# A change to a kernel

A Trainium2 kernel in raw Bass. Each change is traced through the code before it is run; then its result is given, and at the end why.

## The inputs

From the reference program:

~~~python
kernel_name = 'mk_vit_tower_d2_tok_img768_r4_787efd'
~~~

The reference program's inputs, by name, type and shape:

~~~text
x: float32 [64, 64, 64, 3]
L0_tok_W: float32 [768, 192]
L0_tok_b: float32 [192]
L0_tok_pos_emb: float32 [16, 192]
L0_attn_W_qkv: float32 [192, 576]
L0_attn_b_qkv: float32 [576]
L0_ffn_phi: float32 [4, 256, 192]
L0_ffn_w1: float32 [4, 192, 768]
L0_ffn_b1: float32 [4, 768]
L0_ffn_w2: float32 [4, 768, 192]
L0_ffn_b2: float32 [4, 192]
L1_attn_qA: float32 [192, 48]
L1_attn_qB: float32 [48, 192]
L1_attn_kA: float32 [192, 48]
L1_attn_kB: float32 [48, 192]
L1_attn_vA: float32 [192, 48]
L1_attn_vB: float32 [48, 192]
L1_attn_o_w: float32 [192, 192]
L1_ffn_Wg: float32 [192, 4]
L1_ffn_bg: float32 [4]
L1_ffn_Wge: float32 [4, 192, 8]
L1_ffn_bge: float32 [4, 8]
L1_ffn_W1: float32 [32, 192, 768]
L1_ffn_b1: float32 [32, 768]
L1_ffn_W2: float32 [32, 768, 192]
L1_ffn_b2: float32 [32, 192]
~~~

## The kernel

This version passes the check below. Parts that the changes do not touch are left out, as marked.

~~~python
import numpy as np
import concourse.bass as bass
from concourse import mybir
from contextlib import ExitStack
F32 = mybir.dt.float32
BF16 = mybir.dt.bfloat16
U32 = mybir.dt.uint32
I32 = mybir.dt.int32
ACT = mybir.ActivationFunctionType
ALU = mybir.AluOpType
AX = mybir.AxisListType
P = 128
IMAGES, PATCHES, D = 64, 16, 192
TOKENS = IMAGES * PATCHES
TILES = TOKENS // P
TILE_IMAGES = P // PATCHES
KD, NKD = 96, 2
# ... lines 18 to 20 left out
SLOT_E, SLOTS, HID = 4, 256, 768
ALL_SLOTS = SLOT_E * SLOTS
SLOT_CHUNKS = ALL_SLOTS // P
HC = HID // P
HALF = HID // 2
PAIRS = ((0, 0), (0, 1), (0, 2), (1, 0), (1, 1), (2, 0))
PROWS = len(PAIRS) * PATCHES
BROWS = PROWS + 3
G1, E1 = 4, 8
EXPERTS = G1 * E1
TOPK = 4
MOE_TILES = (TOPK * TOKENS + EXPERTS * (P - 1)) // P
LANE_BITS = 7
class Chain:
    def __init__(self, eng, sem, base=0, turn=None):
        self.eng, self.sem, self.base, self.n, self.turn = eng, sem, base, 0, turn
    def after(self, ins):
        self.n += 1
        ins.then_inc(self.sem, 1)
        self.eng.wait_ge(self.sem, self.base + self.n)
        if self.turn is not None:
            self.eng.sem_inc(self.turn, 1)
class Scope(ExitStack):
# ... lines 44 to 47 left out
    def sb(self, name, shape, dt=F32):
        return self.enter_context(self.nc.sbuf_tensor(f"{self.stage}_{name}", shape, dt))
    def ps(self, name, shape, dt=F32):
        return self.enter_context(self.nc.psum_tensor(f"{self.stage}_{name}", shape, dt))
    def sem(self, name):
        sem = self.nc.alloc_semaphore(f"{self.stage}_{name}")
        Scope.ended.append(sem)
        return sem
# ... lines 56 to 62 left out
def embed(nc, g, xT, tokW, pos_rows, tok_b_rows):
    with Scope(nc, "emb") as s:
# ... lines 65 to 69 left out
        w_in = [s.sem(f"w_in{j}") for j in range(PATCH_CHUNKS)]
        rows_in, bias_ready, acc_ready, h_done = (s.sem(n) for n in ("rows_in", "bias_ready", "acc_ready", "h_done"))
        block = s.block()
        @block.sync
        def _(sp):
# ... lines 75 to 77 left out
            sp.dma_start(g.phi[:], g.d_phi).then_inc(g.phi_in, 16)
            sp.dma_start(g.w1[:], g.d_w1).then_inc(g.w1_in, 16)
        @block.scalar
        def _(act):
            act.dma_start(pos[:], pos_rows).then_inc(rows_in, 16)
            act.dma_start(tokb[:], tok_b_rows).then_inc(rows_in, 16)
            act.dma_start(g.ident[:], g.d_ident).then_inc(g.ident_in, 16)
            act.dma_start(g.w2[:], g.d_w2).then_inc(g.w2_in, 16)
        @block.tensor
        def _(pe):
            for j in range(PATCH_CHUNKS):
                pe.wait_ge(w_in[j], 32)
                for i in range(TILES):
                    mm = pe.matmul(acc[i][:, 0:D], x_sb[:, j, i * P:(i + 1) * P], w_sb[:, j, :],
                                   start=(j == 0), stop=(j == PATCH_CHUNKS - 1))
                    if j == PATCH_CHUNKS - 1:
                        mm.then_inc(acc_ready, 1)
        @block.vector
        def _(dve):
            dve.wait_ge(rows_in, 32)
            dve.tensor_tensor(pos[:], pos[:], tokb[:], ALU.add).then_inc(bias_ready, 1)
            dve.wait_ge(bias_ready, 1)
            for i in range(TILES):
                dve.wait_ge(acc_ready, i + 1)
                dve.tensor_tensor(g.h[:, i, :], acc[i][:, 0:D], pos[:], ALU.add).then_inc(h_done, 1)
            dve.wait_ge(h_done, TILES)
def layernorm(nc, g, stage, banks=None, loads=(), loaded=None):
    with Scope(nc, stage) as s:
# ... lines 106 to 108 left out
        psT = banks or [s.ps(f"psT{i}", [P, 512]) for i in range(TILES // 2)]
        stats_ready, mv_ready, step, var_ready, sd_ready, xn_ready, t_ready, xnT_done = (
            s.sem(n) for n in ("stats_ready", "mv_ready", "step", "var_ready", "sd_ready", "xn_ready", "t_ready", "xnT_done"))
        block = s.block()
        @block.sync
        def _(sp):
            for dst, src in loads:
                sp.dma_start(dst, src).then_inc(loaded, 16)
        @block.vector
        def _(dve):
            c = Chain(dve, step)
# ... lines 120 to 125 left out
            dve.tensor_scalar(ve[:], mv[:, :, 1], EPS, None, ALU.add).then_inc(var_ready, 1)
            dve.wait_ge(sd_ready, 1)
            c.after(dve.reciprocal(r[:], sd[:]))
            c.after(dve.tensor_tensor(t[:], r[:], r[:], ALU.mult))
            c.after(dve.tensor_tensor(t[:], t[:], ve[:], ALU.mult))
            c.after(dve.tensor_scalar(t[:], t[:], -0.5, 1.5, ALU.mult, ALU.add))
            c.after(dve.tensor_tensor(r[:], r[:], t[:], ALU.mult))
            c.after(dve.scalar_tensor_tensor(nmr[:], mv[:, :, 0], -1.0, r[:], ALU.mult, ALU.mult))
            for i in range(TILES):
                dve.tensor_scalar(g.xn[:, i, :], g.h[:, i, :], r[:, i:i + 1], nmr[:, i:i + 1],
                                  ALU.mult, ALU.add).then_inc(xn_ready, 1)
        @block.tensor
        def _(pe):
            pe.wait_ge(g.ident_in, 16)
            for i in range(TILES):
                pe.wait_ge(xn_ready, i + 1)
                for k in range(NKD):
                    at = (i % 2 * NKD + k) * P
                    tr = pe.transpose(psT[i // 2][0:KD, at:at + P], g.xn[:, i, k * KD:(k + 1) * KD], g.ident[:])
                tr.then_inc(t_ready, 1)
        @block.scalar
        def _(act):
            act.wait_ge(var_ready, 1)
            act.activation(sd[:], ve[:], ACT.Sqrt).then_inc(sd_ready, 1)
            for j in range(TILES // 2):
                act.wait_ge(t_ready, 2 * j + 2)
                for k in range(NKD):
                    src = psT[j][0:KD, :].rearrange("p (i k c) -> p i k c", i=2, k=NKD)[:, :, k, :]
                    dst = g.xnT[:, k, 2 * j * P:(2 * j + 2) * P].rearrange("p (i c) -> p i c", i=2)
                    act.activation(dst, src, ACT.Copy).then_inc(xnT_done, 1)
HEADS_U = 6
KEYS_DEEP = 3
class Attend:
    def __init__(self, s, g, units, scale, rows, heads_per_group):
        self.s, self.g, self.units, self.scale = s, g, units, scale
# ... lines 161 to 165 left out
        self.nmax, self.rsum, self.rinv = (s.sb(n, [P, 2, HEADS_U]) for n in ("nmax", "rsum", "rinv"))
        self.prob = s.sb("prob", [P, 2, HEADS_U, P])
        self.probT = s.sb("probT", [P, 2, HEADS_U, P])
        self.sc = [s.ps(f"sc{i}", [P, 2, 512]) for i in range(2)]
        self.pt = [s.ps(f"pt{i}", [P, 512]) for i in range(2)]
        self.av = [s.ps(f"av{i}", [P, 512]) for i in range(2)]
        (self.km_pool, self.km_dve, self.sc_ready, self.max_raw, self.max_ready, self.exp_done, self.rinv_ready,
         self.pt_ready, self.ptc_act, self.ptc_dve, self.av_ready, self.av_done) = (
            s.sem(n) for n in ("km_pool", "km_dve", "sc_ready", "max_raw", "max_ready", "exp_done", "rinv_ready",
                               "pt_ready", "ptc_act", "ptc_dve", "av_ready", "av_done"))
    def scores(self, pe, u, operands):
# ... lines 177 to 180 left out
        for b in range(2):
            q, k = operands(u, b)
            mm = pe.matmul(self.sc[u % 2][:, b, 0:3 * P], q, k, start=True, stop=True)
        mm.then_inc(self.sc_ready, 1)
    def transposes(self, pe, u):
# ... lines 186 to 188 left out
        for hd in range(HEADS_U):
            tr = pe.transpose(self.pt[hd // 4][:, (hd % 4) * P:(hd % 4 + 1) * P], self.prob[:, u % 2, hd, :], self.g.ident[:])
        tr.then_inc(self.pt_ready, 1)
# ... lines 192 to 196 left out
    def exps(self, act, u, heads):
# ... lines 198 to 202 left out
        for hd in heads:
            act.activation(self.prob[:, u % 2, hd, :], self.sc[u % 2][:, hd // 3, (hd % 3) * P:(hd % 3 + 1) * P], ACT.Exp,
                           bias=self.nmax[:, u % 2, hd:hd + 1], scale=self.scale,
                           accum_out=self.rsum[:, u % 2, hd:hd + 1]).then_inc(self.exp_done, 1)
    def leave_act(self, act, u):
# ... lines 208 to 210 left out
        act.activation(self.probT[:, u % 2, 0:4, :], self.pt[0][:].rearrange("p (h c) -> p h c", h=4), ACT.Copy
# ... lines 212 to 218 left out
    def maximum(self, dve, u):
# ... lines 220 to 223 left out
        dve.tensor_reduce(self.nmax[:, b, :].rearrange("p (a h) -> p a h", a=2),
                          self.sc[b][:, :, 0:3 * P].rearrange("p a (h c) -> p a h c", h=3), AX.X, ALU.max, negate=True
                          ).then_inc(self.max_raw, 1)
        dve.wait_ge(self.max_raw, u + 1)
        dve.tensor_scalar(self.nmax[:, b, :], self.nmax[:, b, :], self.scale, None, ALU.mult).then_inc(self.max_ready, 1)
    def inverse(self, dve, u):
        dve.wait_ge(self.exp_done, HEADS_U * (u + 1))
        dve.reciprocal(self.rinv[:, u % 2, :], self.rsum[:, u % 2, :]).then_inc(self.rinv_ready, 1)
        dve.wait_ge(self.rinv_ready, u + 1)
def attention0(nc, g, a):
    DH, GH = 16, 6
    KM = KD + TILE_IMAGES
    UNITS = 2 * TILES
    with Scope(nc, "at0") as s:
        w = s.sb("w", [KD, NKD, 3 * D])
        bias = s.sb("bias", [KD, 4])
# ... lines 240 to 242 left out
        w_in, qk_ready, qk_done, v_ready, v_done, step = (
            s.sem(n) for n in ("w_in", "qk_ready", "qk_done", "v_ready", "v_done", "step"))
        banks = [t.sc[0][:, 0], t.sc[0][:, 1], t.sc[1][:, 0], t.sc[1][:, 1], t.pt[0][:], t.pt[1][:], t.av[0][:], t.av[1][:]]
        loads = [(w[:], a["wqkv"]), (bias[:], a["bqk"]), (bv[:], a["bv_rows"]), (t.hm[:], a["head_mask0"])]
        loads += [(t.qT[KD:KM, b, :], a["mask_q"][0:TILE_IMAGES]) for b in range(2)]
        loads += [(t.kTm[KD:KM, b, :, :], a["mask_k"][0:TILE_IMAGES]) for b in range(KEYS_DEEP)]
        layernorm(nc, g, "ln0", banks[0:4], loads, w_in)
        block = s.block()
        def keys(eng, u, heads, sem):
# ... lines 252 to 254 left out
            for hd in heads:
                op = eng.tensor_scalar(t.kTm[0:KD, u % KEYS_DEEP, hd, :], t.kT[:, grp, i * P:(i + 1) * P],
                                       t.hm[:, hd:hd + 1], None, ALU.mult)
            op.then_inc(sem, 1)
        @block.tensor
        def _(pe):
            pe.wait_ge(w_in, 16 * len(loads))
            for n in range(8):
                part, half = n // 2, n % 2
                for k in range(NKD):
                    mm = pe.matmul(banks[n][0:KD, :], w[:, k, part * KD:(part + 1) * KD],
                                   g.xnT[:, k, half * 512:(half + 1) * 512], start=(k == 0), stop=(k == NKD - 1))
                mm.then_inc(qk_ready, 1)
            for i in range(TILES):
                pe.wait_ge(qk_done, i + 1)
                for k in range(NKD):
                    mm = pe.matmul(banks[i][:, 0:D], g.xnT[:, k, i * P:(i + 1) * P], w[:, k, 2 * D:3 * D],
                                   start=(k == 0), stop=(k == NKD - 1))
                mm.then_inc(v_ready, 1)
# ... lines 274 to 276 left out
            def values(u):
                i, grp = u // 2, u % 2
                t.wait_values(pe, u)
                for hd in range(GH):
                    at = (grp * GH + hd) * DH
                    mm = pe.matmul(t.av[u % 2][:, hd * DH:(hd + 1) * DH], t.probT[:, u % 2, hd, :], t.v[:, i, at:at + DH],
                                   start=True, stop=True)
                mm.then_inc(t.av_ready, 1)
# ... lines 285 to 296 left out
        def _(act):
            act.wait_ge(w_in, 16 * len(loads))
            for n in range(8):
# ... lines 300 to 302 left out
                act.activation(dst, banks[n][0:KD, :], ACT.Identity, bias=bias[:, part:part + 1]).then_inc(qk_done, 1)
# ... lines 304 to 317 left out
        def _(dve):
            c = Chain(dve, step)
            dve.wait_ge(w_in, 16 * len(loads))
            for i in range(TILES):
                dve.wait_ge(v_ready, i + 1)
                dve.tensor_tensor(t.v[:, i, :], banks[i][:, 0:D], bv[:], ALU.add).then_inc(v_done, 1)
            def finish(u):
# ... lines 325 to 327 left out
                dve.tensor_tensor(o[:, u % 2, :].rearrange("p (h d) -> p h d", h=GH),
                                  t.av[u % 2][:, 0:GH * DH].rearrange("p (h d) -> p h d", h=GH),
                                  t.rinv[:, u % 2, :].unsqueeze(2).to_broadcast([P, GH, DH]), ALU.mult).then_inc(t.av_done, 1)
                dve.wait_ge(t.av_done, u + 1)
                c.after(dve.tensor_tensor(hs, hs, o[:, u % 2, :], ALU.add))
# ... lines 333 to 347 left out
def attention1(nc, g, a):
    DH, GH, RANK = 32, 3, 48
    KM = KD + TILE_IMAGES + PATCHES
    UNITS = TILES
    with Scope(nc, "at1") as s:
        wa = s.sb("wa", [KD, NKD, 3, RANK])
        wb = s.sb("wb", [RANK, 3, D])
        wr = s.sb("wr", [RANK, 2, D])
        ow = s.sb("ow", [KD, NKD, D])
# ... lines 357 to 361 left out
        w_in, rot_ready, low_ready, low_done, qk_ready, cs_done, rope_done, v_ready, v_done, oT_ready, o_ready, prob_ready, step = (
            s.sem(n) for n in ("w_in", "rot_ready", "low_ready", "low_done", "qk_ready", "cs_done", "rope_done", "v_ready",
                               "v_done", "oT_ready", "o_ready", "prob_ready", "step"))
# ... lines 365 to 372 left out
        def keys(eng, u, heads, sem):
            if u >= KEYS_DEEP:
                eng.wait_ge(t.sc_ready, u - KEYS_DEEP + 1)
            for j in heads:
                op = eng.tensor_scalar(t.kTm[0:KD, u % KEYS_DEEP].rearrange("p (g h) c -> p g h c", g=2)[:, :, j, :],
                                       t.kT[:, :, u * P:(u + 1) * P], t.hm[:, j:j + 1], None, ALU.mult)
            op.then_inc(sem, 1)
        parts = [(x, grp, half) for x in range(2) for grp in range(2) for half in range(2)]
        @block.tensor
        def _(pe):
            pe.wait_ge(w_in, 16 * len(loads))
            for n in range(6):
                x, half = n // 2, n % 2
                for k in range(NKD):
                    mm = pe.matmul(banks[n][0:RANK, :], wa[:, k, x, :], g.xnT[:, k, half * 512:(half + 1) * 512],
                                   start=(k == 0), stop=(k == NKD - 1))
                mm.then_inc(low_ready, 1)
            pe.wait_ge(rot_ready, 4)
            for n, (x, grp, half) in enumerate(parts):
# ... lines 392 to 394 left out
                for r, m in enumerate((wb, wr)):
                    mm = pe.matmul(banks[2 * (n % 4) + r][0:KD, :], m[:, x, grp * KD:(grp + 1) * KD],
                                   low[:, x, half * 512:(half + 1) * 512], start=True, stop=True)
                mm.then_inc(qk_ready, 1)
# ... lines 399 to 403 left out
            def values(u):
                t.wait_values(pe, u)
                for hd in range(HEADS_U):
                    grp, j = hd // GH, hd % GH
                    mm = pe.matmul(t.av[u % 2][j * DH:(j + 1) * DH, grp * P:(grp + 1) * P], t.v[:, u, hd * DH:(hd + 1) * DH],
                                   t.probT[:, u % 2, hd, :], start=True, stop=True)
                mm.then_inc(t.av_ready, 1)
            def project(u):
                pe.wait_ge(oT_ready, u + 1)
                for k in range(NKD):
                    mm = pe.matmul(t.av[u % 2][:, 256:256 + D], oT[:, u % 2, k, :], ow[:, k, :],
                                   start=(k == 0), stop=(k == NKD - 1))
                mm.then_inc(o_ready, 1)
# ... lines 417 to 432 left out
        def _(act):
            for n in range(6):
                x, half = n // 2, n % 2
                act.wait_ge(low_ready, n + 1)
                act.activation(low[:, x, half * 512:(half + 1) * 512], banks[n][0:RANK, :], ACT.Copy).then_inc(low_done, 1)
            def leave_values(u):
# ... lines 439 to 441 left out
                act.activation(oT[:, u % 2, :, :], t.av[u % 2][0:KD, 0:2 * P].rearrange("p (g c) -> p g c", g=2), ACT.Copy
                               ).then_inc(oT_ready, 1)
            t.exps(act, 0, range(HEADS_U))
            for u in range(UNITS):
                if u >= 2:
                    leave_values(u - 2)
                if u + 1 < UNITS:
                    t.exps(act, u + 1, range(HEADS_U // 2))
                t.leave_act(act, u)
                if u + 1 < UNITS:
                    t.exps(act, u + 1, range(HEADS_U // 2, HEADS_U))
            leave_values(UNITS - 2)
            leave_values(UNITS - 1)
        @block.gpsimd
        def _(pool):
            pool.wait_ge(rope_done, len(parts))
            pool.wait_ge(w_in, 16 * len(loads))
            for u in range(UNITS):
                keys(pool, u, (0,), t.km_pool)
        @block.vector
        def _(dve):
            c = Chain(dve, step)
            dve.wait_ge(w_in, 16 * len(loads))
            for x in range(2):
                src = wb[:, x, :].rearrange("p (h r d) -> p h r d", h=HEADS_U, r=2)
                dst = wr[:, x, :].rearrange("p (h r d) -> p h r d", h=HEADS_U, r=2)
                dve.tensor_scalar(dst[:, :, 0, :], src[:, :, 1, :], -1.0, None, ALU.mult).then_inc(rot_ready, 1)
                dve.tensor_copy(dst[:, :, 1, :], src[:, :, 0, :]).then_inc(rot_ready, 1)
            for n, (x, grp, half) in enumerate(parts):
                dst = (t.qT[0:KD] if x == 0 else t.kT[:])[:, grp, half * 512:(half + 1) * 512]
                dve.wait_ge(qk_ready, n + 1)
                if n >= 2:
                    dve.wait_ge(rope_done, n - 1)
                dve.tensor_tensor(rope[:, n % 2, 0, :], banks[2 * (n % 4)][0:KD, :], cosT[:], ALU.mult).then_inc(cs_done, 1)
                dve.tensor_tensor(rope[:, n % 2, 1, :], banks[2 * (n % 4) + 1][0:KD, :], sinT[:], ALU.mult).then_inc(cs_done, 1)
                dve.wait_ge(cs_done, 2 * n + 2)
                dve.tensor_tensor(dst, rope[:, n % 2, 0, :], rope[:, n % 2, 1, :], ALU.add).then_inc(rope_done, 1)
            for i in range(TILES):
                dve.wait_ge(v_ready, i + 1)
                dve.tensor_copy(t.v[:, i, :], banks[i][:, 0:D]).then_inc(v_done, 1)
            def finish(u):
                dve.wait_ge(o_ready, u + 1)
                dve.tensor_tensor(g.h[:, u, :], g.h[:, u, :], t.av[u % 2][:, 256:256 + D], ALU.add).then_inc(t.av_done, 1)
            dve.wait_ge(rope_done, len(parts))
            for u in range(KEYS_DEEP):
                keys(dve, u, (1, 2), t.km_dve)
            t.maximum(dve, 0)
            t.maximum(dve, 1)
            for u in range(UNITS):
                if u + KEYS_DEEP < UNITS:
                    keys(dve, u + KEYS_DEEP, (1, 2), t.km_dve)
                t.inverse(dve, u)
                dve.tensor_tensor(t.prob[:, u % 2], t.prob[:, u % 2], t.rinv[:, u % 2, :].unsqueeze(2).to_broadcast([P, HEADS_U, P]),
                                  ALU.mult).then_inc(prob_ready, 1)
                if u + 2 < UNITS:
                    t.maximum(dve, u + 2)
                t.leave_dve(dve, u)
                if u >= 2:
                    finish(u - 2)
            finish(UNITS - 2)
            finish(UNITS - 1)
            dve.wait_ge(t.av_done, UNITS)
def slot_weights(nc, g, CT, Dn, zn):
# ... lines 505 to 596 stand in the diff
    with Scope(nc, "hid") as s:
        gp = s.sb("gp", [P, 2, 3, WIDE], BF16)
        rest = s.sb("rest", [P, 2, HID])
        b1f = s.sb("b1f", [P, 2, WIDE // P])
        bp = s.sb("bp", [P, 3, WIDE // P], BF16)
        gps = [s.ps(f"gps{i}", [P, 2, 512]) for i in range(4)]
        b_in, step, g_ready, one, rest1, two, three, b_done, g_out = (
            s.sem(n) for n in ("b_in", "step", "g_ready", "one", "rest1", "two", "three", "b_done", "g_out"))
        out_done = [s.sem(f"out_done{i}") for i in range(2)]
        block = s.block()
        steps = [(i, e) for i in range(TILES) for e in range(SLOT_E)]
        @block.sync
        def _(sp):
            sp.dma_start(b1f[:, 0, :], b1).then_inc(b_in, 16)
            for i in range(TILES):
                sp.wait_ge(three, SLOT_E * (i + 1))
                for k in range(3):
                    sp.dma_start(g_dram[k, i * P:(i + 1) * P, :], gp[:, i % 2, k, :]).then_inc(out_done[i % 2], 16)
            sp.wait_ge(b_done, 1)
            sp.dma_start(b_dram.rearrange("k (p c) -> p k c", p=P), bp[:]).then_inc(g_out, 16)
            sp.wait_ge(g_out, 16)
            for k in range(2):
                sp.wait_ge(out_done[k], 48 * TILES // 2)
        @block.tensor
        def _(pe):
            pe.wait_ge(g.w1_in, 16)
            for n, (i, e) in enumerate(steps):
                if n >= 4:
                    pe.wait_ge(rest1, n - 3)
                for half in range(2):
                    for k in range(NKD):
                        at = e * HID + half * HALF
                        mm = pe.matmul(gps[n % 4][:, half, 0:HALF], g.xnT[:, k, i * P:(i + 1) * P],
                                       g.w1[:, k, at:at + HALF], start=(k == 0), stop=(k == NKD - 1))
                mm.then_inc(g_ready, 1)
        def piece(buf, k, e):
            return gp[:, buf, k, e * HID:(e + 1) * HID].rearrange("p (a c) -> p a c", a=2)
        def halves(x):
            return x.rearrange("p (a c) -> p a c", a=2)
        @block.scalar
        def _(act):
            def second(n):
                i, e = steps[n]
                act.wait_ge(rest1, n + 1)
                act.activation(piece(i % 2, 1, e), halves(rest[:, n % 2, :]), ACT.Copy).then_inc(two, 1)
            for n, (i, e) in enumerate(steps):
                act.wait_ge(g_ready, n + 1)
                if i >= 2:
                    act.wait_ge(out_done[i % 2], 48 * (i // 2))
                act.activation(piece(i % 2, 0, e), gps[n % 4][:, :, 0:HALF], ACT.Copy).then_inc(one, 1)
                if n >= 1:
                    second(n - 1)
            second(len(steps) - 1)
        @block.vector
        def _(dve):
            c = Chain(dve, step)
            dve.wait_ge(b_in, 16)
            c.after(dve.tensor_copy(bp[:, 0, :], b1f[:, 0, :]))
            c.after(dve.tensor_tensor(b1f[:, 1, :], b1f[:, 0, :], bp[:, 0, :], ALU.subtract))
            c.after(dve.tensor_copy(bp[:, 1, :], b1f[:, 1, :]))
            dve.tensor_tensor(bp[:, 2, :], b1f[:, 1, :], bp[:, 1, :], ALU.subtract).then_inc(b_done, 1)
            def third(n):
                i, e = steps[n]
                dve.wait_ge(two, n + 1)
                dve.tensor_tensor(piece(i % 2, 2, e), halves(rest[:, n % 2, :]), piece(i % 2, 1, e), ALU.subtract).then_inc(three, 1)
            for n, (i, e) in enumerate(steps):
# ... lines 663 to 665 left out
                dve.tensor_tensor(halves(rest[:, n % 2, :]), gps[n % 4][:, :, 0:HALF], piece(i % 2, 0, e), ALU.subtract).then_inc(rest1, 1)
# ... lines 667 to 669 left out
def slot_experts(nc, g, CT, Dn, zn, b2_rows, g_dram, b_dram):
    TP = TILE_IMAGES // 2
    with Scope(nc, "sle") as s:
        G = s.sb("G", [BROWS, 2, SLOT_E * HID], BF16)
        dp = s.sb("dp", [P, 2, SLOT_CHUNKS, BROWS], BF16)
        rest = s.sb("rest", [P, 2, SLOT_CHUNKS, PATCHES])
        dT = s.sb("dT", [BROWS, 2, ALL_SLOTS], BF16)
        cw = s.sb("cw", [P, 2, SLOT_CHUNKS, 2 * PATCHES])
        H = s.sb("H", [P, 8, HID])
        U = s.sb("U", [P, HID])
        UT = s.sb("UT", [P, HC, SLOT_E, TILE_IMAGES, PATCHES])
        b2 = s.sb("b2", [P, SLOT_E, D])
        acc = s.sb("acc", [P, D])
        identb = s.sb("identb", [P, P], BF16)
        hp = [s.ps(f"hp{i}", [P, 2, 512]) for i in range(2)]
        up = s.ps("up", [P, 2, 512])
        dps = s.ps("dps", [P, 1024], BF16)
        tps = s.ps("tps", [P, 512])
        b_in, consts, identb_ready, turn, step, pstep, pieces_ready, cw_ready, dps_ready, dT_ready, hid_ready, gelu_done, mix_done, \
            u_ready, ut_ready, ut_done, y_ready, y_done = (s.sem(n) for n in (
                "b_in", "consts", "identb_ready", "turn", "step", "pstep", "pieces_ready", "cw_ready", "dps_ready", "dT_ready", "hid_ready",
                "gelu_done", "mix_done", "u_ready", "ut_ready", "ut_done", "y_ready", "y_done"))
        g_in = [s.sem(f"g_in{i}") for i in range(2)]
# ... lines 693 to 706 left out
        def _(sp):
# ... lines 708 to 710 left out
            def pair(r, prev, first, j, tile):
                for p in range(2):
# ... lines 713 to 716 left out
                    for k, copies in ((0, 3), (1, 2), (2, 1)):
                        src = g_dram[k, bass.ds(n * PATCHES, PATCHES), :]
                        for c in range(copies):
                            sp.dma_start(G[row:row + PATCHES, p, :], src).then_inc(g_in[p], 16)
                            row += PATCHES
            program(sp, pair)
        @block.gpsimd
        def _(pool):
# ... lines 725 to 727 left out
            def pieces(n, p, first, image):
# ... lines 729 to 732 left out
                q = PATCHES
                src = Dn[:, :, bass.ds(image * PATCHES, PATCHES)]
                d = dp[:, p]
                c.after(pool.tensor_copy(d[:, :, 0:q], src))
                c.after(pool.tensor_tensor(rest[:, p], src, d[:, :, 0:q], ALU.subtract))
                c.after(pool.tensor_copy(d[:, :, q:2 * q], rest[:, p]))
                c.after(pool.tensor_tensor(d[:, :, 2 * q:3 * q], rest[:, p], d[:, :, q:2 * q], ALU.subtract))
                c.after(pool.tensor_copy(d[:, :, 3 * q:5 * q], d[:, :, 0:2 * q]))
                pool.tensor_copy(d[:, :, 5 * q:6 * q], d[:, :, 0:q]).then_inc(pieces_ready, 1)
            def pair(r, prev, first, j, tile):
                for p in range(2):
# ... lines 744 to 748 left out
                    pool.tensor_copy(cw[:, p, :, p * PATCHES:(p + 1) * PATCHES], CT[:, :, bass.ds(n * PATCHES, PATCHES)]).then_inc(cw_ready, 1)
            program(pool, pair)
            pieces(IMAGES, 0, False, IMAGES - 1)
        @block.tensor
        def _(pe):
# ... lines 754 to 756 left out
            def transpose_pieces(n, p, chunks):
                if chunks[0] == 0:
                    pe.wait_ge(pieces_ready, n + 1)
                    pe.wait_ge(dT_ready, n)
                for c in chunks:
                    tr = pe.transpose(dps[0:BROWS, c * P:(c + 1) * P], dp[:, p, c, :], identb[:])
                if chunks[-1] == SLOT_CHUNKS - 1:
                    tr.then_inc(dps_ready, 1)
            def mix(n, p, r, grp, half):
                pe.wait_ge(gelu_done, 8 * n + 4 * grp + 4)
                if half == 0 and grp == 0:
                    pe.wait_ge(cw_ready, n + 1)
                if p == 0 and grp == 0 and not (isinstance(r, int) and r == 0):
                    pe.wait_ge(u_ready, 2 * r - 1 + half)
                for e in range(SLOT_E):
                    mm = pe.matmul(up[32 * e:32 * e + 32, half, 0:HALF], cw[:, p, 2 * e + grp, :],
                                   H[:, 4 * grp + e, half * HALF:(half + 1) * HALF],
                                   start=(p == 0 and grp == 0), stop=(p == 1 and grp == 1))
                mm.then_inc(mix_done, 1)
            def transpose_u(r, part):
                pe.wait_ge(u_ready, 2 * r + part + 1)
                pe.wait_ge(ut_done, 2 * r + part + 1)
                for c in range(3):
                    at = (3 * part + c) * P
                    tr = pe.transpose(tps[:, c * P:(c + 1) * P], U[:, at:at + P], g.ident[:])
                tr.then_inc(ut_ready, 1)
            def down(t):
                pe.wait_ge(ut_done, 2 * TP * (t + 1) + 1)
                for e in range(SLOT_E):
                    for c in range(HC):
                        mm = pe.matmul(tps[:, 0:D], UT[:, c, e, :, :], g.w2[:, e * HC + c, :],
                                       start=(e == 0 and c == 0), stop=(e == SLOT_E - 1 and c == HC - 1))
                mm.then_inc(y_ready, 1)
            def pair(r, prev, first, j, tile):
                for p in range(2):
                    n = 2 * r + p
                    start = first and p == 0
                    if start:
                        transpose_pieces(0, 0, range(SLOT_CHUNKS))
                    pe.wait_ge(dT_ready, n + 1)
                    pe.wait_ge(g_in[p], 96 * r + 96)
                    for q in range(SLOT_CHUNKS):
# ... lines 799 to 801 left out
                        for half in range(2):
                            at = (c // 2) * HID + half * HALF
                            mm = pe.matmul(hp[q % 2][:, half, 0:HALF], dT[:, p, c * P:(c + 1) * P],
                                           G[:, p, at:at + HALF], start=True, stop=True)
                        mm.then_inc(hid_ready, 1)
# ... lines 807 to 820 left out
            for grp, half in sum(BEFORE, []):
                mix(IMAGES - 1, 1, IMAGES // 2 - 1, grp, half)
            transpose_u(IMAGES // 2 - 1, 0)
            transpose_u(IMAGES // 2 - 1, 1)
            down(TILES - 1)
        @block.scalar
        def _(act):
            def pair(r, prev, first, j, tile):
                for p in range(2):
                    n = 2 * r + p
                    for q in range(SLOT_CHUNKS):
# ... lines 832 to 839 left out
        def _(dve):
            dve.tensor_copy(identb[:], g.ident[:]).then_inc(identb_ready, 1)
# ... lines 842 to 849 left out
            def leave_ut(r, part, j):
                dve.wait_ge(ut_ready, 2 * r + part + 1)
                dve.tensor_copy(UT[:, 3 * part:3 * part + 3, :, bass.ds(2 * j, 2), :],
                                tps[:, 0:3 * P].rearrange("p (c e o n) -> p c e o n", c=3, e=SLOT_E, n=PATCHES)).then_inc(ut_done, 1)
            def finish(t):
                c = Chain(dve, step, base=FIN * t)
                dve.wait_ge(y_ready, t + 1)
                ht = g.h[:, bass.ds(t, 1), :].rearrange("p o d -> p (o d)")
                dve.tensor_tensor(acc[:], tps[:, 0:D], ht, ALU.add).then_inc(y_done, 1)
                dve.wait_ge(y_done, t + 1)
                for e in range(SLOT_E):
                    op = dve.scalar_tensor_tensor(acc[:] if e < SLOT_E - 1 else ht, b2[:, e, :],
                                                  zn[:, bass.ds(t, 1), e:e + 1].rearrange("p o e -> p (o e)"),
                                                  acc[:], ALU.mult, ALU.add)
                    if e < SLOT_E - 1:
                        c.after(op)
                op.then_inc(step, 1)
# ... lines 867 to 882 left out
            for half in range(2):
                leave_u(IMAGES // 2 - 1, half)
            for part in range(2):
                leave_ut(IMAGES // 2 - 1, part, TP - 1)
            finish(TILES - 1)
            dve.wait_ge(step, FIN * TILES)
def soft_moe(nc, g, a):
    with Scope(nc, "smoe") as s:
        CT = s.sb("CT", [P, SLOT_CHUNKS, TOKENS])
        Dn = s.sb("Dn", [P, SLOT_CHUNKS, TOKENS])
        zn = s.sb("zn", [P, TILES, SLOT_E])
        g_dram = nc.dram_tensor("g_pieces", (3, TOKENS, SLOT_E * HID), BF16).ap()
        b_dram = nc.dram_tensor("b_pieces", (3, SLOT_E * HID), BF16).ap()
        slot_weights(nc, g, CT, Dn, zn)
        hidden_pieces(nc, g, a["b1"], g_dram, b_dram)
        slot_experts(nc, g, CT, Dn, zn, a["b2_rows"], g_dram, b_dram)
class Globals:
    pass
def route(nc, g, a, rt, xn_dram):
    SETS = TILES * G1 + TILES
    LOWEST = float(np.finfo(np.float32).min)
    with Scope(nc, "rte") as s:
        wg = s.sb("wg", [KD, NKD, G1 + EXPERTS])
# ... lines 906 to 918 left out
        lg = s.sb("lg", [P, TILES, G1 + EXPERTS])
# ... lines 920 to 928 left out
        both = s.sb("both", [P, SETS, E1])
# ... lines 930 to 936 left out
        ps_lg, ps_pos, ps_cnt, ps_row = (s.ps(n, [P, 512]) for n in ("ps_lg", "ps_pos", "ps_cnt", "ps_row"))
        val_ready, mask_ready = s.sem("val_ready"), s.sem("mask_ready")
        c_in, lg_ready, ones_ready, diff_ready, exp_ready, sel_ready, pos_ready, in_ready, step = (
            s.sem(n) for n in ("c_in", "lg_ready", "ones_ready", "diff_ready", "exp_ready", "sel_ready", "pos_ready",
                               "in_ready", "step"))
        xn_out, row_ready, owner_ready, owner_out, slot_done = (
            s.sem(n) for n in ("xn_out", "row_ready", "owner_ready", "owner_out", "slot_done"))
# ... lines 944 to 954 left out
        def _(pe):
            pe.wait_ge(c_in, 16 * len(loads))
            for i in range(TILES):
                for k in range(NKD):
                    mm = pe.matmul(ps_lg[:, i * 36:(i + 1) * 36], g.xnT[:, k, i * P:(i + 1) * P], wg[:, k, :],
                                   start=(k == 0), stop=(k == NKD - 1))
            mm.then_inc(lg_ready, 1)
# ... lines 962 to 967 left out
            pe.matmul(ps_cnt[0:1, P:P + MOE_TILES], owner[:], g.ident[:, 0:MOE_TILES], start=True, stop=True).then_inc(owner_out, 1)
            for n in range(TILES * TOPK):
                if n % (TILES * TOPK // 4) == 0:
                    pe.wait_ge(in_ready, 3 * (n // (TILES * TOPK // 4) + 1))
                mm = pe.matmul(ps_row[:, 0:2 * MOE_TILES], in_lane[:, n, :], row_in[:, n].rearrange("p a t -> p (a t)"), start=(n == 0), stop=(n == TILES * TOPK - 1))
            mm.then_inc(row_ready, 1)
        @block.scalar
        def _(act):
            act.wait_ge(diff_ready, 1)
            act.activation(ev[:], ev[:], ACT.Exp).then_inc(exp_ready, 1)
        @block.vector
        def _(dve):
            c = Chain(dve, step)
# ... lines 981 to 983 left out
            dve.wait_ge(lg_ready, 1)
            c.after(dve.tensor_tensor(lg[:], ps_lg[:, 0:TILES * 36].rearrange("p (i n) -> p i n", i=TILES),
                                      bg[:].unsqueeze(1).to_broadcast([P, TILES, 36]), ALU.add))
            GROUPS = TILES * G1
            dve.tensor_copy(val[:, GROUPS:, 0:G1], lg[:, :, 0:G1]).then_inc(val_ready, 1)
            dve.tensor_copy(val[:, 0:GROUPS].rearrange("p (i g) e -> p i (g e)", g=G1), lg[:, :, G1:]).then_inc(val_ready, 1)
            dve.wait_ge(val_ready, 2)
            wide = lambda x: x.unsqueeze(2).to_broadcast([P, SETS, E1])
            for n in range(2):
                c.after(dve.tensor_reduce(best[:, n], val[:], AX.X, ALU.max))
                c.after(dve.tensor_tensor(equal[:], val[:], wide(best[:, n]), ALU.is_equal))
                c.after(dve.tensor_tensor(equal[:], equal[:], order[:].unsqueeze(1).to_broadcast([P, SETS, E1]), ALU.mult))
                c.after(dve.tensor_reduce(top[:], equal[:], AX.X, ALU.max))
                c.after(dve.tensor_tensor(took[:, n], equal[:], wide(top[:]), ALU.is_equal))
                if n == 0:
                    c.after(dve.scalar_tensor_tensor(val[:], took[:, 0], LOWEST, val[:], ALU.mult, ALU.add))
            dve.tensor_tensor(ev[:], best[:, 1], best[:, 0], ALU.subtract).then_inc(diff_ready, 1)
            c.after(dve.tensor_tensor(both[:], took[:, 0], took[:, 1], ALU.add))
            groups = lambda x: x[:, GROUPS:, 0:G1].unsqueeze(3).to_broadcast([P, TILES, G1, E1])
            experts = lambda x: x[:, 0:GROUPS].rearrange("p (i g) e -> p i g e", g=G1)
            split = lambda x: x.rearrange("p i (g e) -> p i g e", g=G1)
            c.after(dve.tensor_tensor(split(sel[:]), experts(both), groups(both), ALU.mult))
            c.after(dve.memset(cum[:, 0, :], 0.0))
            for i in range(TILES):
                op = dve.tensor_tensor(cum[:, i + 1, :], cum[:, i, :], sel[:, i, :], ALU.add)
# ... lines 1009 to 1011 left out
            for k in range(TOPK):
                dve.tensor_tensor(split(mask[:, k]), experts(took[:, k % 2]), groups(took[:, k // 2]), ALU.mult).then_inc(mask_ready, 1)
            dve.wait_ge(exp_ready, 1)
            c.after(dve.tensor_scalar(share[:, 0], ev[:], 1.0, None, ALU.add))
            c.after(dve.reciprocal(share[:, 0], share[:, 0]))
            c.after(dve.tensor_tensor(share[:, 1], ev[:], share[:, 0], ALU.mult))
            for n in range(2):
                c.after(dve.tensor_tensor(part[:, n], took[:, n, GROUPS:, 0:G1].unsqueeze(1).to_broadcast([P, 2, TILES, G1]),
                                          share[:, :, 0:GROUPS].rearrange("p b (i g) -> p b i g", g=G1), ALU.mult))
            c.after(dve.tensor_reduce(gate[:].rearrange("p a b i -> p (a b i)"), part[:].rearrange("p a b i g -> p (a b i) g"), AX.X, ALU.add))
            for n in range(2):
                c.after(dve.tensor_tensor(rt.gate[:, :, 2 * n:2 * n + 2].rearrange("p i b -> p b i"), gate[:, n],
                                          share[:, n, GROUPS:].unsqueeze(1).to_broadcast([P, 2, TILES]), ALU.mult))
# ... lines 1025 to 1029 left out
            c.after(dve.tensor_tensor(over, cnt[:].unsqueeze(2).to_broadcast([P, EXPERTS, TILES]),
                                      steps[:].unsqueeze(1).to_broadcast([P, EXPERTS, TILES]), ALU.is_gt))
# ... lines 1032 to 1037 left out
            dve.tensor_reduce(owner[:], incl[:], AX.X, ALU.add).then_inc(owner_ready, 1)
# ... lines 1039 to 1050 left out
            for n in range(0, TILES * TOPK, quarter):
# ... lines 1052 to 1055 left out
                dve.tensor_tensor(row_in[:, at, 0], in_tile[:, at], wide(row_tile, MOE_TILES), ALU.mult).then_inc(in_ready, 1)
                dve.tensor_tensor(row_in[:, at, 1], in_tile[:, at], wide(row_lane, MOE_TILES), ALU.mult).then_inc(in_ready, 1)
# ... lines 1058 to 1068 left out
def expert_tiles(nc, g, a, rt, xn_dram, y_dram):
    DEEP = 3
    ROUNDS = MOE_TILES // DEEP
    with Scope(nc, "ext") as s:
# ... lines 1073 to 1083 left out
        xi_ready, yi_ready, xp_ready, xT_done, hid_ready, gelu_done, y_ready, y_done, consts, turn = (
            s.sem(n) for n in ("xi_ready", "yi_ready", "xp_ready", "xT_done", "hid_ready", "gelu_done", "y_ready",
                               "y_done", "consts", "turn"))
        w1_in, w2_in, x_in, y_out = ([s.sem(f"{n}{i}") for i in range(DEEP)] for n in ("w1_in", "w2_in", "x_in", "y_out"))
# ... lines 1088 to 1110 left out
        def _(pe):
            pe.wait_ge(consts, 2)
            def transpose_x(t, p, r):
# ... lines 1114 to 1116 left out
                for k in range(NKD):
                    tr = pe.transpose(xp[0:KD, k * P:(k + 1) * P], x[:, p, k * KD:(k + 1) * KD], g.ident[:])
                tr.then_inc(xp_ready, 1)
            def up(t, p, r, first):
# ... lines 1121 to 1124 left out
                for c in range(HC):
                    for k in range(NKD):
                        rows = KD + k
                        mm = pe.matmul(hp[p][:, c // 3, (c % 3) * P:(c % 3 + 1) * P], w1[0:rows, p, k, c * P:(c + 1) * P],
                                       xT[0:rows, p, k, :], start=(k == 0), stop=(k == NKD - 1))
                mm.then_inc(hid_ready, 1)
# ... lines 1131 to 1138 left out
            def tile(t, p, r, first, last):
                if first and p == 0:
                    transpose_x(0, 0, 0)
                if not (last and p == DEEP - 1):
                    transpose_x(t + 1, (p + 1) % DEEP, r + (p + 1) // DEEP)
                up(t, p, r, first)
                if not (first and p == 0):
                    down(t - 1, (p - 1) % DEEP, r + (p - 1) // DEEP)
# ... lines 1147 to 1157 left out
        def _(dve):
# ... lines 1159 to 1162 left out
            def leave_x(t, p, first):
# ... lines 1164 to 1166 left out
                dve.tensor_copy(xT[0:KD, p], xp[0:KD, 0:2 * P].rearrange("p (k c) -> p k c", k=NKD)).then_inc(xT_done, 1)
# ... lines 1168 to 1173 left out
            def tile(t, p, r, first, last):
                if first and p == 0:
                    for q in range(DEEP):
                        index(0, q, q)
                    leave_x(0, 0, True)
                if not (last and p == DEEP - 1):
                    leave_x(t + 1, (p + 1) % DEEP, first and p + 1 < DEEP)
                if not last:
                    dve.wait_ge(x_in[p], 16 * r + 16)
                    index(0, t + DEEP, p)
                if not (first and p == 0):
                    leave_y(t - 1, (p - 1) % DEEP, r + (p - 1) // DEEP, first)
# ... lines 1186 to 1202 left out
            def tile(t, p, r, first, last):
                if not last:
                    pool.wait_ge(xp_ready, t + 1)
                    gather(t + DEEP, p)
                if not (first and p == 0):
                    scatter(t - 1, (p - 1) % DEEP, r + (p - 1) // DEEP, first and p == 1)
# ... lines 1209 to 1215 left out
def combine(nc, g, rt, y_dram, out):
    with Scope(nc, "cmb") as s:
        rows = s.sb("rows", [P, TILES, TOPK, D])
        row_in = [s.sem(f"row_in{i}") for i in range(TILES)]
        h_step = [s.sem(f"h_step{i}") for i in range(TILES)]
# ... lines 1221 to 1229 left out
        def _(dve):
            for i in range(0, TILES, 2):
                dve.wait_ge(row_in[i], 16)
                dve.wait_ge(row_in[i + 1], 16)
                for k in range(TOPK):
                    for j in (i, i + 1):
                        if k > 0:
                            dve.wait_ge(h_step[j], k)
                        dve.scalar_tensor_tensor(g.h[:, j, :], rows[:, j, k, :], rt.gate[:, j, k:k + 1], g.h[:, j, :],
                                                 ALU.mult, ALU.add).then_inc(h_step[j], 1)
# ... lines 1240 to 1258 left out
def build(nc, a, out, upto=99, dump=None):
    Scope.ended = []
    with Scope(nc, "vit") as s:
# ... lines 1262 to 1264 left out
        g.xnT = s.sb("xnT", [KD, NKD, TOKENS])
        g.ident = s.sb("ident", [P, P])
        g.phi = s.sb("phi", [KD, NKD, ALL_SLOTS])
# ... lines 1268 to 1285 left out
        def _(sp):
            sp.dma_start(out.rearrange("(i p) d -> p i d", p=P), g.h[:]).then_inc(g.out_done, 16)
            sp.wait_ge(g.out_done, 16)
            for sem in (g.phi_in, g.w1_in, g.w2_in, g.ident_in):
                sp.wait_ge(sem, 16)
# ... lines 1291 to 1361 left out
~~~

## The check

Each version is built for the chip and then run in the instruction-level simulator with its race detector on. The run must end, and the outputs must be finite and agree with the reference within bounds. A version can fail by a data race, a semaphore race, a deadlock, NaN or inf, wrong values, a read of memory that it has not written, or a refusal by the build. The simulator fills memory that was never written with NaN and refuses most reads of bytes that still belong to an earlier tile. The race detector takes semaphore waits and drains, with what follows from them, as order. Queue order serves between TensorE's matmuls and transposes, except in the row-tile case below; on another engine it does not order a compute instruction's write after an earlier compute instruction's read, whatever the distance. It also counts as data races, when nothing orders them, two engines on one PSUM bank and 32-partition quadrant, reads included; two matmuls from different row tiles of one tiling mode into one bank and quadrant; and two Pool instructions in which different Q7 cores both read or both write the same 16 partitions, the cores being counted from each operand's start partition. A wait on an engine's compute instruction covers its earlier compute instructions. Most reads of SBUF or PSUM bytes last written under another tensor's name are refused, padding included.

## Change 1, to the kernel above

~~~diff
--- before.py
+++ after.py
@@ -505,92 +505,100 @@
     with Scope(nc, "slw") as s:
         nmax, zsum, rz = (s.sb(n, [P, 2]) for n in ("nmax", "zsum", "rz"))
         ze = s.sb("ze", [P, 2, SLOT_E])
-        ex = s.sb("ex", [P, 2, ALL_SLOTS])
-        dmax, dsum = (s.sb(n, [P, 2, IMAGES]) for n in ("dmax", "dsum"))
-        cl = s.ps("cl", [P, 2, 512])
-        dl = s.ps("dl", [P, 2, 2, 512])
+        lg, ex = (s.sb(n, [P, 2, ALL_SLOTS]) for n in ("lg", "ex"))
+        dmax, dsum = (s.sb(n, [P, 2, SLOT_CHUNKS, TILE_IMAGES]) for n in ("dmax", "dsum"))
+        cl = s.ps("cl", [P, 2, 2, 512])
+        dl = s.ps("dl", [P, 2, 512])
         tp = s.ps("tp", [P, 2, 512])
-        step, cl_ready, cmax_ready, cexp_ready, cw_ready, tp_ready, ct_done, dl_ready, dsub_ready, dexp_ready = (
-            s.sem(n) for n in ("step", "cl_ready", "cmax_ready", "cexp_ready", "cw_ready", "tp_ready", "ct_done",
-                               "dl_ready", "dsub_ready", "dexp_ready"))
+        step, cl_ready, lg_ready, cmax_ready, cexp_ready, rz_ready, cw_ready, tp_ready, ct_done, dl_ready, dsub_ready, dexp_ready = (
+            s.sem(n) for n in ("step", "cl_ready", "lg_ready", "cmax_ready", "cexp_ready", "rz_ready", "cw_ready", "tp_ready",
+                               "ct_done", "dl_ready", "dsub_ready", "dexp_ready"))
         block = s.block()
+        def chunks(bank):
+            return bank[:].rearrange("p a (c t) -> p (a c) t", c=SLOT_CHUNKS // 2)
+        def tile(x, i):
+            return x[:, :, i * P:(i + 1) * P]
         @block.tensor
         def _(pe):
             pe.wait_ge(g.phi_in, 16)
-            def combine_transposed(i):
-                pe.wait_ge(cw_ready, i + 1)
+            def transposed(bank, src, ready):
+                for c in range(SLOT_CHUNKS):
+                    tr = pe.transpose(chunks(bank)[:, c, :], src[:, c * P:(c + 1) * P], g.ident[:])
+                tr.then_inc(ready, 1)
+            for i in range(TILES + 1):
+                if i < TILES:
+                    if i >= 2:
+                        pe.wait_ge(lg_ready, i - 1)
+                        pe.wait_ge(cexp_ready, SLOT_E * (i - 1))
+                    for half in range(2):
+                        for k in range(NKD):
+                            mm = pe.matmul(cl[:, i % 2, half, :], g.xnT[:, k, i * P:(i + 1) * P],
+                                           g.phi[:, k, half * 512:(half + 1) * 512], start=(k == 0), stop=(k == NKD - 1))
+                    mm.then_inc(cl_ready, 1)
                 if i >= 1:
-                    pe.wait_ge(ct_done, i)
-                for c in range(SLOT_CHUNKS):
-                    tr = pe.transpose(tp[:, c // 4, (c % 4) * P:(c % 4 + 1) * P], ex[:, i % 2, c * P:(c + 1) * P], g.ident[:])
-                tr.then_inc(tp_ready, 1)
-            for i in range(TILES):
-                if i >= 1:
-                    pe.wait_ge(cexp_ready, SLOT_E * i)
-                for half in range(2):
-                    for k in range(NKD):
-                        mm = pe.matmul(cl[:, half, :], g.xnT[:, k, i * P:(i + 1) * P], g.phi[:, k, half * 512:(half + 1) * 512],
-                                       start=(k == 0), stop=(k == NKD - 1))
-                mm.then_inc(cl_ready, 1)
-                if i >= 2:
-                    pe.wait_ge(dsub_ready, i - 1)
-                for half in range(2):
-                    for k in range(NKD):
-                        mm = pe.matmul(dl[:, i % 2, half, :], g.phi[:, k, i * P:(i + 1) * P], g.xnT[:, k, half * 512:(half + 1) * 512],
-                                       start=(k == 0), stop=(k == NKD - 1))
-                mm.then_inc(dl_ready, 1)
-                if i >= 1:
-                    combine_transposed(i - 1)
-            combine_transposed(TILES - 1)
+                    pe.wait_ge(lg_ready, i)
+                    if i >= 2:
+                        pe.wait_ge(dsub_ready, i - 1)
+                    transposed(dl, lg[:, (i - 1) % 2], dl_ready)
+                    pe.wait_ge(cw_ready, i)
+                    if i >= 2:
+                        pe.wait_ge(ct_done, i - 1)
+                    transposed(tp, ex[:, (i - 1) % 2], tp_ready)
         @block.scalar
         def _(act):
-            def leave(i):
-                act.wait_ge(tp_ready, i + 1)
-                act.activation(CT[:, :, i * P:(i + 1) * P], tp[:].rearrange("p a (c t) -> p (a c) t", c=4), ACT.Copy).then_inc(ct_done, 1)
-            for i in range(TILES):
-                act.wait_ge(cmax_ready, i + 1)
-                if i >= 2:
-                    act.wait_ge(tp_ready, i - 1)
-                for e in range(SLOT_E):
-                    act.activation(ex[:, i % 2, e * SLOTS:(e + 1) * SLOTS], cl[:, e // 2, (e % 2) * SLOTS:(e % 2 + 1) * SLOTS],
-                                   ACT.Exp, bias=nmax[:, i % 2:i % 2 + 1], accum_out=ze[:, i % 2, e:e + 1]).then_inc(cexp_ready, 1)
-                act.wait_ge(dsub_ready, i + 1)
-                act.activation(Dn[:, i, :], Dn[:, i, :], ACT.Exp).then_inc(dexp_ready, 1)
+            for i in range(TILES + 1):
+                b = i % 2
+                if i < TILES:
+                    act.wait_ge(cl_ready, i + 1)
+                    if i >= 2:
+                        act.wait_ge(dl_ready, i - 1)
+                    act.activation(lg[:, b, :].rearrange("p (a c) -> p a c", a=2), cl[:, b], ACT.Copy).then_inc(lg_ready, 1)
+                    act.wait_ge(cmax_ready, i + 1)
+                    if i >= 2:
+                        act.wait_ge(tp_ready, i - 1)
+                    for e in range(SLOT_E):
+                        act.activation(ex[:, b, e * SLOTS:(e + 1) * SLOTS], cl[:, b, e // 2, (e % 2) * SLOTS:(e % 2 + 1) * SLOTS],
+                                       ACT.Exp, bias=nmax[:, b:b + 1], accum_out=ze[:, b, e:e + 1]).then_inc(cexp_ready, 1)
                 if i >= 1:
-                    leave(i - 1)
-            leave(TILES - 1)
+                    act.wait_ge(dsub_ready, i)
+                    act.activation(tile(Dn, i - 1), tile(Dn, i - 1), ACT.Exp).then_inc(dexp_ready, 1)
+                if i < TILES:
+                    act.wait_ge(rz_ready, i + 1)
+                    act.activation(ex[:, b, :], ex[:, b, :], ACT.Copy, scale=rz[:, b:b + 1]).then_inc(cw_ready, 1)
+                if i >= 1:
+                    act.wait_ge(tp_ready, i)
+                    act.activation(tile(CT, i - 1), chunks(tp), ACT.Copy).then_inc(ct_done, 1)
         @block.vector
         def _(dve):
             c = Chain(dve, step)
             def by_image(x):
-                return x.rearrange("p (b n) -> p b n", n=PATCHES)
+                return x.rearrange("p c (b n) -> p c b n", n=PATCHES)
             def spread(x):
-                return x.unsqueeze(2).to_broadcast([P, IMAGES, PATCHES])
+                return x.unsqueeze(3).to_broadcast([P, SLOT_CHUNKS, TILE_IMAGES, PATCHES])
             def normalise(i):
+                d, total = by_image(tile(Dn, i)), dsum[:, i % 2]
+                dve.wait_ge(dexp_ready, i + 1)
+                c.after(dve.tensor_reduce(total, d, AX.X, ALU.add))
+                c.after(dve.reciprocal(total, total))
+                c.after(dve.tensor_tensor(d, d, spread(total), ALU.mult))
+            for i in range(TILES + 1):
                 b = i % 2
-                dve.wait_ge(dexp_ready, i + 1)
-                c.after(dve.tensor_reduce(dsum[:, b, :], by_image(Dn[:, i, :]), AX.X, ALU.add))
-                c.after(dve.reciprocal(dsum[:, b, :], dsum[:, b, :]))
-                c.after(dve.tensor_tensor(by_image(Dn[:, i, :]), by_image(Dn[:, i, :]), spread(dsum[:, b, :]), ALU.mult))
-            for i in range(TILES):
-                b = i % 2
-                dve.wait_ge(cl_ready, i + 1)
-                dve.tensor_reduce(nmax[:, b:b + 1], cl[:], AX.XY, ALU.max, negate=True).then_inc(cmax_ready, 1)
-                dve.wait_ge(dl_ready, i + 1)
-                for half in range(2):
-                    c.after(dve.tensor_reduce(dmax[:, b, 32 * half:32 * half + 32], by_image(dl[:, b, half, :]), AX.X, ALU.max))
-                for half in range(2):
-                    op = dve.tensor_tensor(by_image(Dn[:, i, half * 512:(half + 1) * 512]), by_image(dl[:, b, half, :]),
-                                           dmax[:, b, 32 * half:32 * half + 32].unsqueeze(2).to_broadcast([P, 32, PATCHES]),
-                                           ALU.subtract)
-                op.then_inc(dsub_ready, 1)
-                dve.wait_ge(cexp_ready, SLOT_E * (i + 1))
-                c.after(dve.tensor_reduce(zsum[:, b:b + 1], ze[:, b, :], AX.X, ALU.add))
-                c.after(dve.reciprocal(rz[:, b:b + 1], zsum[:, b:b + 1]))
-                c.after(dve.tensor_scalar(zn[:, i, :], ze[:, b, :], rz[:, b:b + 1], None, ALU.mult))
-                dve.tensor_scalar(ex[:, b, :], ex[:, b, :], rz[:, b:b + 1], None, ALU.mult).then_inc(cw_ready, 1)
+                if i < TILES:
+                    dve.wait_ge(cl_ready, i + 1)
+                    dve.tensor_reduce(nmax[:, b:b + 1], cl[:, b], AX.XY, ALU.max, negate=True).then_inc(cmax_ready, 1)
                 if i >= 1:
-                    normalise(i - 1)
+                    dve.wait_ge(dl_ready, i)
+                    c.after(dve.tensor_reduce(dmax[:, 1 - b], by_image(chunks(dl)), AX.X, ALU.max))
+                    dve.tensor_tensor(by_image(tile(Dn, i - 1)), by_image(chunks(dl)), spread(dmax[:, 1 - b]), ALU.subtract
+                                      ).then_inc(dsub_ready, 1)
+                if i < TILES:
+                    dve.wait_ge(cexp_ready, SLOT_E * (i + 1))
+                    c.after(dve.tensor_reduce(zsum[:, b:b + 1], ze[:, b, :], AX.X, ALU.add))
+                    dve.reciprocal(rz[:, b:b + 1], zsum[:, b:b + 1]).then_inc(rz_ready, 1)
+                    dve.wait_ge(rz_ready, i + 1)
+                    c.after(dve.tensor_scalar(zn[:, i, :], ze[:, b, :], rz[:, b:b + 1], None, ALU.mult))
+                if i >= 2:
+                    normalise(i - 2)
             normalise(TILES - 1)
 def hidden_pieces(nc, g, b1, g_dram, b_dram):
     WIDE = SLOT_E * HID
~~~

### Trace

1. The diff, hunk by hunk.
   - Buffers: `lg` [P,2,1024] is new in SBUF. `dmax` and `dsum` become [P,2,8,8]. PSUM `cl` grows to [P,2,2,512], `dl` shrinks to [P,2,512], and `tp` stays.
   - Semaphores: `lg_ready` and `rz_ready` are added.
   - Helpers: `chunks` views two banks as [P,8,128], and `tile` slices 128 tokens.
   - TensorE: the dispatch-logit matmuls are gone. `transposed` fills `dl` from `lg` and `tp` from `ex`. The loop runs to TILES + 1.
   - ScalarE: it copies `cl` to `lg`, does the exps, the Dn exp, the `ex` scaling (formerly VectorE) and the CT copy.
   - VectorE: it does the max from `cl`, max and subtract from `dl`, the sums, `rz`, `zn`, and `normalise(i - 2)`.

2. PSUM size. `cl` is 2·2·512·4 = 8192 bytes per partition, four banks; `dl` is two banks and `tp` two. The sum is eight banks of 2 KiB, the 16 KiB that the Trainium skill's PSUM page gives. SBUF grows by 8 KiB for `lg` in a stage holding only `ex` and small tiles beside CT and Dn. The later stage holds `H` at 24 KiB, `G` at 12 KiB and `UT` at 12 KiB beside the same CT and Dn, so space is not in question.

3. Shapes. `chunks(dl)` merges a (step 512) with c (step 128, count 4) into 8 steps of 128, which is regular. `by_image` gives [P,8,8,16], and the reduce over X gives [P,8,8], matching `dmax[:, 1 - b]`. `spread` gives [P,8,8,16] with a last step of 0. The same three-free-dim broadcast form stands in `split(mask[:, k])` times `groups(...)`. Transposes write fp32 [P,128] pieces, four per bank, none crossing a bank. No illegal operand appears.

4. Does the new order deadlock? At i=0 TensorE fills `cl[:,0]` and raises `cl_ready` to 1. ScalarE copies (`lg_ready` 1) and waits `cmax_ready` 1, which VectorE's first reduce gives. Four exps take `cexp_ready` to 4; VectorE raises `rz_ready` to 1; ScalarE scales `ex`, `cw_ready` 1. At i=1 TensorE fills `cl[:,1]`, waits `lg_ready` 1, transposes into `dl` (`dl_ready` 1), waits `cw_ready` 1, and transposes into `tp`. ScalarE's `dsub_ready` 1 comes from VectorE after `dl_ready` 1. Its `rz_ready` 2 needs `cexp_ready` 8, already issued ahead. At i=8 only the transposes, Dn exp, CT copy and `normalise(6)` remain, then `normalise(7)` with `dexp_ready` 8, which ScalarE reaches at i=8. Every wait is met.

5. Slot reuse of `cl`, `lg` and `ex`. For i=2 TensorE waits `lg_ready` 1 and `cexp_ready` 4 before rewriting `cl[:,0]`. The exps follow `cmax_ready` 1, so the VectorE max of tile 0 is covered too. `lg[:,0]` is rewritten by ScalarE after `dl_ready` 1, whose transposes read it. `ex[:,0]` is rewritten after `tp_ready` 1. These close.

6. ScalarE scaling in place: `act.activation(ex[:, b, :], ex[:, b, :], ACT.Copy, scale=rz[:, b:b + 1])`. Is the exp's output complete when it starts? `rz_ready` i+1 follows VectorE's wait on `cexp_ready` 4(i+1), so that wait carries the order. The `rz` and `nmax` rewrites at i+2 come after later `cexp_ready` steps behind those ScalarE reads. `ze` is rewritten at i+2 after `cmax_ready` i+3, which VectorE raises after its waited `zn` step.

7. Reads of `cl[:, b]`. Two engines now read it on the same signal. ScalarE:
   `act.wait_ge(cl_ready, i + 1)` then `act.activation(lg[:, b, :]..., cl[:, b], ACT.Copy).then_inc(lg_ready, 1)`.
   VectorE: `dve.wait_ge(cl_ready, i + 1)` then `dve.tensor_reduce(nmax[:, b:b + 1], cl[:, b], AX.XY, ALU.max, negate=True).then_inc(cmax_ready, 1)`.
   Is one held for the other? At i=0 ScalarE's only wait before the copy is `cl_ready` 1; `cmax_ready` 1 stands after the copy. VectorE's only wait is `cl_ready` 1, and it never waits on `lg_ready` anywhere. Both then read both banks of `cl[:,0]`, all four quadrants, with no order.

8. Do later trips differ? At i=2 ScalarE adds `dl_ready` 1, and VectorE has earlier waits on tiles 0 and 1; none concerns the other's read of tile 2. At i=7 the pattern is the same. In the removed version ScalarE's reads of `cl` came only after `cmax_ready`, so the reduce and the exps were serial. Here the exps still are, but the copy is not. The Trainium skill's PSUM page says a ScalarE read with a VectorE read on one bank and quadrant raises the collision error, and the stated detector counts reads.

9. Remaining places. `dl` is written by TensorE at i≥2 after `dsub_ready` i−1, and read only by VectorE, whose max and subtract are chained. `tp` is written after `ct_done` i−1 and read only by ScalarE after `tp_ready` i. Dn tile i−1 passes VectorE → ScalarE (`dsub_ready`) → VectorE (`dexp_ready`). CT and Dn end in the same [slot, chunk, token] layout, and the per-image softmax over 16 patches is unchanged arithmetically.

10. Weighing. No build obstacle, hang or value fault was found. The copy and the maximum of step 7 share two banks unordered from the first tile on; that is the detector's stated bank conflict, independent of timing. Forecast: a data race, first met on `cl` at tile 0.

Verdict before the run: it fails with a data race (chance of passing: 4 in 100).

### Result

The version failed with a data race.

~~~text
PsumBankConflict: PSUM bank conflict (core 0): Activation READ(slw_cl) and the earlier DVE READ(slw_cl) both use PSUM bank 0, partitions 0-31, and nothing orders them: the earlier instruction is DVE instruction #224 and engine Activation is only synchronized with DVE instructions through #223.
Prior Instruction I-1746 : DVE TensorReduce wait:S[slw_cl_ready]>=1 out=[dt.float32@slw_nmax_set:[[2, 128], [1, 1]]] in=[dt.float32@slw_cl_set:[[2048, 128], [512, 2], [1, 512]]] op=AluOpType.max axis=AxisListType.XY negate=True  update:S[slw_cmax_ready]++1
Current Instruction I-1628 : ACT Activation wait:S[slw_cl_ready]>=1 out=[dt.float32@slw_lg_set:[[2048, 128], [1, 1024]]] in=[dt.float32@slw_cl_set:[[2048, 128], [1, 1024]], 0, 1, 0] func=ActivationFunctionType.Copy  update:S[slw_lg_ready]++1
~~~

## Trying a fix

Step 7 found this fault: I-1628 is ScalarE's copy from slw_cl to slw_lg, I-1746 is VectorE's maximum, both released by slw_cl_ready 1 and meeting on bank 0. One must wait; making the maximum wait on `lg_ready` i + 1 supplies the order for every tile.

~~~diff
--- before.py
+++ after.py
@@ -585,5 +585,5 @@
                 b = i % 2
                 if i < TILES:
-                    dve.wait_ge(cl_ready, i + 1)
+                    dve.wait_ge(lg_ready, i + 1)
                     dve.tensor_reduce(nmax[:, b:b + 1], cl[:, b], AX.XY, ALU.max, negate=True).then_inc(cmax_ready, 1)
                 if i >= 1:
~~~

The copy completes before the maximum, and the exps already wait for `cmax_ready`, so all reads of one `cl` tile become serial. The copy needs nothing from that tile's maximum, so no cycle forms; `lg_ready` i + 2 comes after `cmax_ready` i + 1, which keeps the count safe. No space is added. The remaining risk is a second fault in the dispatch transposes or the scaled copy that the conflict hid; none was found on recounting. Chance of passing: 90 in 100.

The patched version passed the check.

The run confirms that the maximum behind `lg_ready` i + 1 removes the bank conflict for all eight tiles, and that the longer wait chain ends with right values; it was not run on a chip. The patch cures the fault and keeps the whole change. It gives up the overlap of the copy with the same tile's maximum, which the bank rule forbids anyway. The printed lines show no other place to mend.

## Why change 1 failed

The deciding rule, in the stated check, is that two engines on one bank and quadrant conflict when nothing orders them, reads included; the Trainium skill's PSUM page says so of accesses at the same time. In the version before the change, ScalarE's first read of `cl` was an exp, behind `act.wait_ge(cmax_ready, i + 1)`.

A chip would be at risk too: the skill measured ScalarE-read with VectorE-read as raising the collision error, mostly with wrong data, when the accesses overlap. This kernel on a chip: not run.

The trace in hindsight. Step 7 decided it, and step 8's account of the earlier protection by `cmax_ready` also holds.

Step 3 is false in "`split(mask[:, k])` times `groups(...)`": `split(mask[:, k])` is the output, and the inputs are `experts(...)` and `groups(...)`. Step 4 is false in "At i=8 only the transposes, Dn exp, CT copy and `normalise(6)` remain": VectorE's maximum of `dl` and its subtract into Dn for tile 7 also run at i=8, and that subtract raises the `dsub_ready` 8 on which the Dn exp waits. Its conclusion that every wait is met stands. The verdict rests on neither.

Recounts hold: eight PSUM banks, 8 KiB for `lg`, `cexp_ready` 8 at i=1, `dsub_ready` i−1 before `dl` is rewritten.

The failing run stopped at tile 0, so it did not test the later tiles of step 8. The patched version ran through all of them, and no second fault showed; that bears out the slot reuse of steps 5, 6 and 9 in the patched version.

To carry over. When a change adds a second engine's read of a PSUM bank, check that waits or drains, or what follows from them, order it with the first engine's read of that bank and quadrant; both waiting on the same producer's semaphore gives no such order.
